# A change to a kernel

A Trainium2 kernel in Tile. Each change is traced through the code before it is run; then its result is given, and at the end why.

## The kernel

This version passes the check below. Parts that the changes do not touch are left out, as marked.

~~~python
from contextlib import ExitStack
import concourse.bass as bass
import concourse.tile as tile
from concourse import mybir
from concourse._compat import with_exitstack
from concourse.masks import make_identity
F32 = mybir.dt.float32
U32 = mybir.dt.uint32
U8 = mybir.dt.uint8
AF = mybir.ActivationFunctionType
ALU = mybir.AluOpType
AX = mybir.AxisListType
PSUM = bass.MemoryType.PSUM
P = 128
D = 256
B = 16
# ... lines 17 to 21 left out
ROWS = {}
# ... lines 23 to 30 left out
NALL = ROWS["bkv_main"][0]
def bc(ap, axis, n):
    u = ap.unsqueeze(axis)
    shape = list(u.shape)
    shape[axis] = n
    return u.to_broadcast(shape)
class Net:
    def __init__(self, ctx, tc, a, out, nb):
        self.ctx, self.tc, self.nc, self.a, self.out, self.nb = ctx, tc, tc.nc, a, out, nb
        self.turn = 0
    def evac(self, out, in_, eng=None):
        if eng is None:
            eng = "v" if self.turn % 2 else "s"
            self.turn += 1
        if eng == "v":
            self.nc.vector.tensor_copy(out, in_)
        else:
            self.nc.scalar.copy(out, in_)
    def setup(self):
        nc, tc, ctx, a = self.nc, self.tc, self.ctx, self.a
        self.cpool = cp = ctx.enter_context(tc.tile_pool(name="const", bufs=1))
        self.wpool = ctx.enter_context(tc.tile_pool(name="weights", bufs=1))
        self.x = [cp.tile([P, D], F32, tag=f"x{b}", name=f"x{b}") for b in range(self.nb)]
        nc.sync.dma_start(out=self.x[0], in_=a["x"][0])
        self.rows = cp.tile([P, NALL], F32, tag="rows", name="rows")
        nc.scalar.dma_start(out=self.rows, in_=a["rows"][0:NALL].partition_broadcast(P))
        for b in range(1, self.nb):
# ... lines 58 to 65 stand in the diff
        self.mask16 = self.consts[:, 4:8]
        self.iota8 = self.consts[:, 8:16]
        self.ident = cp.tile([P, P], F32, tag="ident", name="ident")
        make_identity(nc, self.ident)
        self.eps5 = cp.tile([P, 1], F32, tag="eps5", name="eps5")
        nc.gpsimd.memset(self.eps5, 1e-5)
        self.mhalf = cp.tile([P, 1], F32, tag="mhalf", name="mhalf")
        nc.gpsimd.memset(self.mhalf, -0.5)
        self.eps6 = cp.tile([P, 1], F32, tag="eps6", name="eps6")
        nc.gpsimd.memset(self.eps6, 1e-6)
        self.ones = cp.tile([P, P], F32, tag="ones", name="ones")
        nc.gpsimd.memset(self.ones, 1.0)
    def row(self, name):
        at, w = ROWS[name]
        return self.rows[:, at : at + w]
    def load(self, pool, name, tag):
        src = self.a[name]
        n = src.shape[1]
        t = pool.tile([P, n], F32, tag=tag, name=f"w_{name}")
        step = 2048
        for i, at in enumerate(range(0, n, step)):
            end = min(n, at + step)
            self.nc.sync.dma_start(out=t[:, at:end], in_=src[:, at:end])
        return t
    def rsqrt_pool(self, out, var, n):
        self.nc.gpsimd.tensor_tensor(out, var, self.eps5.to_broadcast([P, n]), ALU.add)
        self.nc.gpsimd.tensor_tensor(out, out, self.mhalf.to_broadcast([P, n]), ALU.pow)
    def ln(self, pool, bs, tag="xn", rsqrt=None):
# ... lines 94 to 96 left out
        mv = pool.tile([P, n, 2], F32, tag="ln_mv", name=f"mv{bs[0]}")
        for i, b in enumerate(bs):
            nc.vector.bn_stats(out=st[:, i, :], in_=self.x[b])
            nc.vector.bn_aggr(out=mv[:, i, :], in_=st[:, i, :])
        rs = pool.tile([P, n], F32, tag="ln_rs", name=f"rs{bs[0]}")
        if rsqrt:
            rsqrt(rs, mv[:, :, 1], n)
        else:
            sd = pool.tile([P, n], F32, tag="ln_sd", name=f"sd{bs[0]}")
            nc.scalar.activation(sd, mv[:, :, 1], AF.Sqrt, bias=self.eps5)
            nc.vector.reciprocal(rs, sd)
        xn = pool.tile([P, n, D], F32, tag=tag, name=f"xn{bs[0]}")
        for i, b in enumerate(bs):
            nc.vector.tensor_scalar(
                xn[:, i, :], self.x[b], mv[:, i, 0:1], rs[:, i : i + 1], ALU.subtract, ALU.mult
            )
        return xn
    def lnT(self, pool, psum, bs, ptag="tr", rsqrt=None):
        nc = self.nc
        xn = self.ln(pool, bs, rsqrt=rsqrt)
        n = len(bs)
        xT = pool.tile([P, 2, n * P], F32, tag="xnT", name=f"xnT{bs[0]}")
        for c in range(2):
            ps = psum.tile([P, 512], F32, tag=ptag, name=f"pxT{bs[0]}_{c}")
            for i in range(n):
                nc.tensor.transpose(
                    ps[:, i * P : (i + 1) * P], xn[:, i, c * P : (c + 1) * P], self.ident
                )
            self.evac(xT[:, c, :], ps[:, : n * P])
        return xn, xT
    def groups(self, n):
        return [list(range(at, min(at + n, self.nb))) for at in range(0, self.nb, n)]
    def transposes(self, psum, src, n, name, tag="tr"):
        ps = psum.tile([P, n, P], F32, tag=tag, name=name)
        for i in range(n):
            self.nc.tensor.transpose(ps[:, i, :], src(i), self.ident)
        return ps
    def rope_tables(self):
        nc = self.nc
        n = B * 4
        with self.tc.tile_pool(name="rope", bufs=1) as pool:
            self.cosT = self.cpool.tile([P, B, 4, 2], F32, tag="cosT", name="cosT")
            self.sinT = self.cpool.tile([P, B, 4, 2], F32, tag="sinT", name="sinT")
            pos = pool.tile([P, B, 2], F32, tag="pos", name="pos")
            nc.sync.dma_start(out=pos, in_=self.a["pos"])
            ang = pool.tile([P, B, 2, 2], F32, tag="ang", name="ang")
# ... lines 143 to 145 left out
            for shift, is_cos in ((TWO_PI / 4, True), (0.0, False)):
# ... lines 147 to 149 left out
                nc.vector.tensor_scalar(k, t, 1.0 / TWO_PI, MAGIC, ALU.mult, ALU.add)
                nc.vector.tensor_scalar(k, k, MAGIC, None, ALU.subtract)
                nc.vector.scalar_tensor_tensor(t, k, -TWO_PI_HI, t, ALU.mult, ALU.add)
                nc.vector.scalar_tensor_tensor(t, k, -TWO_PI_LO, t, ALU.mult, ALU.add)
# ... lines 154 to 156 left out
                s3 = s.rearrange("p (b q) -> p b q", b=B)
# ... lines 158 to 163 left out
    def l0_attn(self, w):
        nc, tc = self.nc, self.tc
        Wq = [w[:, s * 512 : (s + 1) * 512].rearrange("p (k n) -> p k n", k=2) for s in range(2)]
        Wk = [w[:, 1024 + s * D : 1024 + (s + 1) * D] for s in range(2)]
        Wv = w[:, 1536:1792]
        Wo = w[:, 1792:2304].rearrange("p (c n) -> p c n", c=2)
        with ExitStack() as es:
            op = es.enter_context(tc.tile_pool(name="l0o", bufs=1))
            xp = es.enter_context(tc.tile_pool(name="l0x", bufs=2))
            sp = es.enter_context(tc.tile_pool(name="l0s", bufs=2))
            ep = es.enter_context(tc.tile_pool(name="l0e", bufs=3))
            mm = es.enter_context(tc.tile_pool(name="l0mm", bufs=2, space=PSUM))
            sc = es.enter_context(tc.tile_pool(name="l0sc", bufs=1, space=PSUM))
            od = es.enter_context(tc.tile_pool(name="l0od", bufs=2, space=PSUM))
# ... lines 178 to 180 left out
            self.ones_of = c0[:, 6:262].rearrange("p (g r) -> p g r", g=8)
            self.spread = c0[:, 262:518].rearrange("p (c n) -> p c n", c=2)
            self.less = op.tile([P, 2, P], F32, tag="less", name="less")
            nc.gpsimd.tensor_tensor(self.less, bc(c0[:, 0:2], 2, P), bc(self.ones, 1, 2), ALU.mult)
# ... lines 185 to 187 left out
            groups = self.groups(4)
            parts = {}
            def rotate(gi, xT):
                qT, kT = self.l0_rotate(xp, sp, mm, groups[gi], xT, Wq, Wk)
                for i, b in enumerate(groups[gi]):
                    tok = slice(i * P, (i + 1) * P)
# ... lines 194 to 199 left out
            for b in range(self.nb):
                nxt = None
                if b + 1 < self.nb:
                    if b % 4 == 1 and b // 4 + 1 < len(groups):
                        ahead = self.lnT(xp, mm, groups[b // 4 + 1], ptag="mm")[1]
# ... lines 205 to 217 left out
    def l0_rotate(self, xp, sp, mm, bs, xT, Wq, Wk):
# ... lines 219 to 223 left out
            ps = mm.tile([P, 512], F32, tag="mm", name=f"pt{g}_{k}")
# ... lines 225 to 231 left out
        cT = self.ctxT[:, g : g + len(bs), :].rearrange("p b t -> p (b t)")
        qT = xp.tile([P, 2, n], F32, tag="qT", name=f"qT{g}")
        kT = xp.tile([P, 2, n], F32, tag="kT", name=f"kT{g}")
        for c in range(2):
            cols = slice(c * P, (c + 1) * P)
# ... lines 237 to 239 left out
                    ps = mm.tile([P, 512], F32, tag="mm", name=f"p{name}{g}_{c}_{s}")
# ... lines 241 to 250 left out
    def l0_blocks(self, sp, b, qT, kT):
# ... lines 252 to 258 left out
        now["mx"] = sp.tile([P, 32], F32, tag="mx", name=f"mx{b}")
        return now
    def l0_maxima(self, sp, sc, b, c, now):
        nc = self.nc
        S = sc.tile([P, 4, 4, P], F32, tag="s", name=f"S{b}_{c}")
        for j in range(4):
            rows = slice(32 * j, 32 * j + 32)
            nc.tensor.matmul(S[:, j], now["qT"][rows, c, :], now["kbd"][rows, c], start=True, stop=True)
        mx = now["mx"].rearrange("p (g i) -> p g i", i=4)
# ... lines 268 to 274 left out
        nc.gpsimd.tensor_copy(wide, bc(now["mx"], 1, 4))
        ps = mm.tile([P, P], F32, tag="mm", name=f"pmx{b}")
# ... lines 277 to 280 left out
    def l0_values(self, mm, b, now, vpad, Wv):
        nc = self.nc
        pv = mm.tile([P, 8, 4, 8], F32, tag="mm", name=f"pv{b}")
# ... lines 284 to 287 left out
    def l0_terms(self, ep, sc, b, c, now):
# ... lines 289 to 291 left out
        for j in range(4):
            rows = slice(32 * j, 32 * j + 32)
# ... lines 294 to 296 left out
        for j in range(4):
            rows = slice(32 * j, 32 * j + 32)
            nc.tensor.matmul(flat(T[:, j]), self.less[rows, c, :], flat(now["mxbd"][rows]), start=False, stop=True)
        E = ep.tile([P, 4, 4, P], F32, tag="E", name=f"E{b}_{c}")
# ... lines 301 to 303 left out
    def l0_heads(self, od, b, c, now, vpad):
# ... lines 305 to 307 left out
        o, E = now["o"], now["E"]
# ... lines 309 to 321 left out
    def l0_out(self, sp, mm, b, now, Wo):
        nc = self.nc
        o = now["o"]
        rs = sp.tile([P, P], F32, tag="rs", name=f"rs{b}")
        nc.vector.reciprocal(rs, o[:, 2, :])
        pr = mm.tile([P, 2, P], F32, tag="mm", name=f"pr{b}")
# ... lines 328 to 331 left out
        oT = sp.tile([P, 2, P], F32, tag="oT", name=f"oT{b}")
        nc.vector.tensor_tensor(oT, o[:, 0:2, :], rw, ALU.mult)
        nc.gpsimd.tensor_tensor(self.x[b], self.x[b], self.row("bout0"), ALU.add)
        py = mm.tile([P, D], F32, tag="mm", name=f"py{b}")
# ... lines 336 to 338 left out
    def project(self, sp, tr, mm, b, o, Wo, bias):
        nc = self.nc
        pT = self.transposes(tr, lambda i: o[:, i * P : (i + 1) * P], 2, f"poT{b}")
        oT = sp.tile([P, 2, P], F32, tag="oT", name=f"oT{b}")
        nc.scalar.copy(oT, pT)
        nc.gpsimd.tensor_tensor(self.x[b], self.x[b], self.row(bias), ALU.add)
        py = mm.tile([P, D], F32, tag="mm", name=f"py{b}")
        for c in range(2):
            nc.tensor.matmul(py, oT[:, c, :], Wo[:, c, :], start=c == 0, stop=c == 1)
        nc.vector.tensor_tensor(self.x[b], py, self.x[b], ALU.add)
    def l0_ffn(self, w):
        nc, tc = self.nc, self.tc
        Wq = w[:, 0:1024].rearrange("p (c n) -> p c n", c=2)
# ... lines 352 to 354 left out
        with ExitStack() as es:
            xp = es.enter_context(tc.tile_pool(name="f0x", bufs=2))
            sp = es.enter_context(tc.tile_pool(name="f0s", bufs=2))
            gp = es.enter_context(tc.tile_pool(name="f0g", bufs=8))
            hp = es.enter_context(tc.tile_pool(name="f0h", bufs=8))
            mm = es.enter_context(tc.tile_pool(name="f0mm", bufs=4, space=PSUM))
            rp = es.enter_context(tc.tile_pool(name="f0rp", bufs=3, space=PSUM))
            yp = es.enter_context(tc.tile_pool(name="f0yp", bufs=1, space=PSUM))
# ... lines 363 to 371 left out
                ps = mm.tile([P, 4, P], F32, tag="mm", name=f"fq{b}")
# ... lines 373 to 377 left out
                qT = sp.tile([P, 4, P], F32, tag="qT", name=f"fqT{b}")
# ... lines 379 to 382 left out
                ps = mm.tile([P, 4, P], F32, tag="mm", name=f"fh{b}_{q}")
# ... lines 384 to 407 left out
                        py = yp.tile([P, D], F32, tag="py", name=f"fy{b}")
# ... lines 409 to 414 left out
        for hp in range(2):
            ps = mm.tile([P, 512], F32, tag="mm", name=f"fs{b}_{hp}")
# ... lines 417 to 480 left out
        Wq = w[:, 0:4096].rearrange("p (c n) -> p c n", c=2)
        Wk = w[:, 4096:5120]
        Wv = w[:, 5120:6144]
        Wo = w[:, 6144:10240].rearrange("p (h n) -> p h n", h=16)
        scale = 1.0 / 128.0**0.5
# ... lines 486 to 507 left out
                kT = xp.tile([P, 8, n], F32, tag="kT", name=f"kT{bs[0]}")
                for h in range(8):
                    ps = mm.tile([P, 512], F32, tag="mm", name=f"pk{bs[0]}_{h}")
                    nc.tensor.matmul(ps[:, :n], Wk[:, h * P : (h + 1) * P], cT, start=True, stop=True)
                    self.evac(kT[:, h, :], ps[:, :n])
                qT = xp.tile([P, 16, n], F32, tag="qT", name=f"qT{bs[0]}", bufs=1)
                for h in range(16):
                    ps = mm.tile([P, 512], F32, tag="mm", name=f"pq{bs[0]}_{h}")
# ... lines 516 to 524 left out
                        ps = mm.tile([P, 512], F32, tag="mm", name=f"pv{b}_{s}")
# ... lines 526 to 529 left out
                    py = pop.tile([P, D], F32, tag="py", name=f"py{b}")
                    for grp in range(4):
                        S = mm.tile([P, 4, P], F32, tag="mm", name=f"S{b}_{grp}")
# ... lines 533 to 535 left out
                        E = sp.tile([P, 4, P], F32, tag="E", name=f"E{b}_{grp}")
                        nc.vector.tensor_tensor(E, S, bc(mb[:, b, :], 1, 4), ALU.add)
                        mx = sp.tile([P, 4], F32, tag="mx", name=f"mx{b}_{grp}")
                        nc.vector.tensor_reduce(mx, E, AX.X, ALU.max)
                        nc.vector.tensor_scalar(mx, mx, -BIG / 10, -scale, ALU.max, ALU.mult)
                        rs = sp.tile([P, 4], F32, tag="rs", name=f"rs{b}_{grp}")
# ... lines 542 to 551 left out
    def attend(self, sp, tr, pvp, py, b, grp, E, v, share, Wo):
        nc = self.nc
        pT = self.transposes(tr, lambda i: E[:, i, :], 4, f"pT{b}_{grp}")
        eT = sp.tile([P, 4, P], F32, tag="eT", name=f"eT{b}_{grp}")
        nc.vector.tensor_copy(eT, pT)
        po = pvp.tile([P, 4, P], F32, tag="po", name=f"po{b}_{grp}")
        for j in range(0, 4, share):
            nc.tensor.matmul(
                po[:, j : j + share, :].rearrange("p h q -> p (h q)"),
                v(4 * grp + j),
                eT[:, j : j + share, :].rearrange("p h q -> p (h q)"),
                start=True,
                stop=True,
            )
        oT = sp.tile([P, 4, P], F32, tag="oT", name=f"oT{b}_{grp}")
        self.evac(oT, po)
        for j in range(4):
            h = 4 * grp + j
            nc.tensor.matmul(py, oT[:, j, :], Wo[:, h, :], start=h == 0, stop=h == 15)
    def l1_ffn(self, w):
        nc, tc = self.nc, self.tc
        W = w[:, 0:12288].rearrange("p (e m c n) -> p e m c n", e=8, m=3, c=2)
# ... lines 574 to 576 left out
        with ExitStack() as es:
            op = es.enter_context(tc.tile_pool(name="f1o", bufs=1))
            xp = es.enter_context(tc.tile_pool(name="f1x", bufs=2))
            sp = es.enter_context(tc.tile_pool(name="f1s", bufs=2))
            tr = es.enter_context(tc.tile_pool(name="f1tr", bufs=2, space=PSUM))
# ... lines 582 to 584 left out
            groups = self.groups(4)
            ahead = self.lnT(xp, tr, groups[0])
            for gi, bs in enumerate(groups):
                _, xT = ahead
                if gi + 1 < len(groups):
                    ahead = self.lnT(xp, tr, groups[gi + 1])
                nb, n = len(bs), len(bs) * P
                probs = self.route(sp, mm, bs, xT, Wr)
                pT = tr.tile([8, 4, P], F32, tag="tr", name=f"prT{bs[0]}")
# ... lines 594 to 598 left out
                    ps = mm.tile([P, 512], F32, tag="mm", name=f"pbd{b}")
# ... lines 600 to 604 left out
                        ps = mm.tile([P, 512], F32, tag="mm", name=f"pu{bs[0]}_{e}_{m}")
# ... lines 606 to 612 left out
                        ps = mm.tile([P, 512], F32, tag="mm", name=f"pg{bs[0]}_{e}_{m}")
# ... lines 614 to 621 left out
                            ps = mm.tile([P, 2, D], F32, tag="mm", name=f"pd{b}_{e}")
# ... lines 623 to 630 left out
    def route(self, sp, mm, bs, xT, Wr):
        nc = self.nc
        g0, nb = bs[0], len(bs)
        small = lambda tag, dt=F32: sp.tile([P, nb, 8], dt, tag=tag, name=f"{tag}{g0}")
        ps = mm.tile([P, 4, 8], F32, tag="mm", name=f"pr{g0}")
# ... lines 636 to 669 left out
    def l2_attn(self, w):
        nc, tc = self.nc, self.tc
        Wq = w[:, 0:512].rearrange("p (c n) -> p c n", c=2)
        Wm = w[:, 512:1024]
        Wd = w[:, 1024:1536]
        Wo = w[:, 1536:2048].rearrange("p (c n) -> p c n", c=2)
        with ExitStack() as es:
            op = es.enter_context(tc.tile_pool(name="l2o", bufs=1))
            xp = es.enter_context(tc.tile_pool(name="l2x", bufs=2))
            sp = es.enter_context(tc.tile_pool(name="l2s", bufs=3))
            mm = es.enter_context(tc.tile_pool(name="l2mm", bufs=3, space=PSUM))
            tr = es.enter_context(tc.tile_pool(name="l2tr", bufs=3, space=PSUM))
            pvp = es.enter_context(tc.tile_pool(name="l2pv", bufs=2, space=PSUM))
# ... lines 683 to 690 left out
            ):
                for name, part in ((main, slice(0, 112)), (dca, slice(112, P))):
                    at, width = ROWS[name]
# ... lines 694 to 698 left out
            groups = self.groups(2)
            ahead = self.lnT(xp, tr, groups[0])
            for gi, bs in enumerate(groups):
                _, xT = ahead
                if gi + 1 < len(groups):
                    ahead = self.lnT(xp, tr, groups[gi + 1])
                nb = len(bs)
                qk = xp.tile([P, nb, 2, 16, 16], F32, tag="qk", name=f"qk{bs[0]}")
                v = xp.tile([P, nb, D], F32, tag="v", name=f"v{bs[0]}")
                for i, b in enumerate(bs):
                    pq = mm.tile([P, 512], F32, tag="mm", name=f"pq{b}")
# ... lines 710 to 716 left out
                    pk = mm.tile([P, 512], F32, tag="mm", name=f"pk{b}")
# ... lines 718 to 726 left out
    def norm_heads(self, sp, bs, qk, nw, nbi):
        nc = self.nc
        nb = len(bs)
# ... lines 730 to 735 left out
        sq = sp.tile([P, n, 16], F32, tag="nsq", name=f"nsq{bs[0]}", bufs=1)
# ... lines 737 to 739 left out
        nc.scalar.activation(r, r, AF.Sqrt, bias=self.eps6, scale=1.0 / 16)
# ... lines 741 to 745 left out
    def l2_batch(self, sp, mm, tr, pvp, b, qk, v, Wo):
        nc = self.nc
        qkf = qk.rearrange("p t h d -> p (t h d)")
        ps = self.transposes(tr, lambda i: qkf[:, i * P : (i + 1) * P], 4, f"pqkT{b}")
        qT = sp.tile([P, 2, P], F32, tag="qT", name=f"qT{b}", bufs=2)
        nc.scalar.copy(qT, ps[:, 0:2, :])
        kbd = sp.tile([P, 2, 4, P], F32, tag="kbd", name=f"kbd{b}", bufs=2)
        for c in range(2):
            nc.vector.tensor_tensor(kbd[:, c], bc(ps[:, 2 + c, :], 1, 4), bc(self.mask16, 2, P), ALU.mult)
        po = pvp.tile([P, 16, 16], F32, tag="po", name=f"po{b}")
        sets = (slice(0, 112), slice(112, P))
        for grp in range(4):
            c, j = grp // 2, grp % 2
            rows = slice(64 * j, 64 * j + 64)
            S = mm.tile([P, 4, P], F32, tag="mm", name=f"S{b}_{grp}")
            nc.tensor.matmul(
                S.rearrange("p h k -> p (h k)"),
                qT[rows, c, :],
                kbd[rows, c].rearrange("p h k -> p (h k)"),
# ... lines 765 to 767 left out
            mx = sp.tile([P, 2, 4], F32, tag="mx", name=f"mx{b}_{grp}")
            E = sp.tile([P, 4, P], F32, tag="E", name=f"E{b}_{grp}")
            for s, keys in enumerate(sets):
                nc.vector.tensor_reduce(mx[:, s, :], S[:, :, keys], AX.X, ALU.max)
            for s, keys in enumerate(sets):
                nc.vector.tensor_tensor(
                    E[:, :, keys], S[:, :, keys], bc(mx[:, s, :], 2, keys.stop - keys.start), ALU.subtract
                )
            nc.scalar.activation(E, E, AF.Exp, scale=0.25)
            rs = sp.tile([P, 2, 4], F32, tag="rs", name=f"rs{b}_{grp}")
            for s, keys in enumerate(sets):
                nc.vector.tensor_reduce(rs[:, s, :], E[:, :, keys], AX.X, ALU.add)
            nc.vector.reciprocal(rs, rs)
            for s, keys in enumerate(sets):
                nc.gpsimd.tensor_tensor(
                    E[:, :, keys], E[:, :, keys], bc(rs[:, s, :], 2, keys.stop - keys.start), ALU.mult
                )
            pT = self.transposes(tr, lambda i: E[:, i, :], 4, f"pT{b}_{grp}")
            eT = sp.tile([P, 4, P], F32, tag="eT", name=f"eT{b}_{grp}")
            nc.scalar.copy(eT, pT)
            for i in range(4):
                h = 4 * grp + i
                nc.tensor.matmul(po[:, h, :], eT[:, i, :], v[:, h * 16 : (h + 1) * 16], start=True, stop=True)
        o = sp.tile([P, D], F32, tag="o", name=f"o{b}")
        nc.scalar.copy(o, po.rearrange("p h d -> p (h d)"))
        self.project(sp, tr, mm, b, o, Wo, "bo2")
    def ternary(self, pool, psum, w, cols, parts, count):
        nc = self.nc
        n = len(cols)
        ab = pool.tile([P, n], F32, tag="ab", name=f"ab{cols[0][0]}")
        nc.gpsimd.memset(ab, 0.0)
        for i, ((at, end), p) in enumerate(zip(cols, parts)):
            nc.vector.tensor_reduce(ab[:p, i : i + 1], w[:p, at:end], AX.X, ALU.add, apply_absolute_value=True)
        tot = pool.tile([P, 1], F32, tag="tot", name=f"tot{cols[0][0]}")
        nc.vector.tensor_reduce(tot, ab, AX.X, ALU.add)
        ps = psum.tile([P, 512], F32, tag="mm", name=f"ptot{cols[0][0]}")
        nc.tensor.matmul(ps[:, 0:1], self.ones, tot, start=True, stop=True)
        s = pool.tile([P, 3], F32, tag="s", name=f"s{cols[0][0]}")
# ... lines 806 to 808 left out
        for i, ((at, end), p) in enumerate(zip(cols, parts)):
            W = w[:p, at:end]
            hi = pool.tile([P, end - at], F32, tag="hi", name=f"hi{at}")[:p]
            lo = pool.tile([P, end - at], F32, tag="lo", name=f"lo{at}")[:p]
            nc.vector.tensor_scalar(hi, W, s[:p, 1:2], s[:p, 0:1], ALU.is_gt, ALU.mult)
            nc.vector.tensor_scalar(lo, W, s[:p, 2:3], s[:p, 0:1], ALU.is_lt, ALU.mult)
            nc.vector.tensor_tensor(hi, hi, lo, ALU.subtract)
            nc.vector.tensor_tensor(hi, hi, W, ALU.subtract)
            nc.vector.tensor_tensor(W, W, hi, ALU.add)
    def l2_ffn(self, w):
# ... lines 819 to 821 left out
        chunks = [(at, min(P, H - at)) for at in range(0, H, P)]
        NC = len(chunks)
        with ExitStack() as es:
            xp = es.enter_context(tc.tile_pool(name="f2x", bufs=2))
            sp = es.enter_context(tc.tile_pool(name="f2s", bufs=2))
            tr = es.enter_context(tc.tile_pool(name="f2tr", bufs=2, space=PSUM))
            mm = es.enter_context(tc.tile_pool(name="f2mm", bufs=6, space=PSUM))
            groups = self.groups(4)
            ahead = self.lnT(xp, tr, groups[0])
            self.ternary(sp, mm, w, [(0, 2 * H)], [P], H * D)
            self.ternary(sp, mm, w, [(2 * H, 4 * H)], [P], H * D)
            o2 = 4 * H
            self.ternary(
                sp, mm, w, [(o2, o2 + 5 * D), (o2 + 5 * D, o2 + 6 * D)], [P, chunks[-1][1]], H * D
# ... lines 836 to 838 left out
            W2 = w[:, o2 : o2 + 6 * D].rearrange("p (k n) -> p k n", k=6)
            for gi, bs in enumerate(groups):
                _, xT = ahead
                if gi + 1 < len(groups):
                    ahead = self.lnT(xp, tr, groups[gi + 1])
                n = len(bs) * P
                gT = xp.tile([P, NC, n], F32, tag="gT", name=f"gT{bs[0]}")
                for k, (at, m) in enumerate(chunks):
                    p1 = mm.tile([P, 512], F32, tag="mm", name=f"p1_{bs[0]}_{k}")
                    p3 = mm.tile([P, 512], F32, tag="mm", name=f"p3_{bs[0]}_{k}")
                    for ps, Wx in ((p1, W1), (p3, W3)):
                        for c in range(2):
                            nc.tensor.matmul(
                                ps[:m, :n], Wx[:, c, at : at + m], xT[:, c, :], start=c == 0, stop=c == 1
                            )
                    nc.scalar.activation(gT[:m, k, :], p1[:m, :n], AF.Silu)
                    nc.vector.tensor_tensor(gT[:m, k, :], p3[:m, :n], gT[:m, k, :], ALU.mult)
                for i, b in enumerate(bs):
                    py = mm.tile([P, 512], F32, tag="mm", name=f"py{b}")
                    for k, (at, m) in enumerate(chunks):
                        nc.tensor.matmul(
                            py[:, :D], gT[:m, k, i * P : (i + 1) * P], W2[:m, k, :], start=k == 0, stop=k == NC - 1
                        )
                    nc.vector.tensor_tensor(self.x[b], py[:, :D], self.x[b], ALU.add)
    def l3_attn(self, w):
# ... lines 864 to 961 stand in the diff
        t3 = t.rearrange("p (k j) -> p k j", j=32)
        sc = pool.tile([P, nblk], F32, tag=f"{tag}sc", name=f"{tag}sc")
        nc.vector.tensor_reduce(sc, t3, AX.X, ALU.max, apply_absolute_value=True)
        nc.vector.tensor_scalar(sc, sc, 1.0 / 448.0, 1e-30, ALU.mult, ALU.max)
        rc = pool.tile([P, nblk], F32, tag=f"{tag}rc", name=f"{tag}rc")
        nc.vector.reciprocal(rc, sc)
        nc.vector.tensor_tensor(t3, t3, bc(rc, 2, 32), ALU.mult)
        m = pool.tile([P, n], F32, tag=f"{tag}m", name=f"{tag}m")
        nc.vector.tensor_scalar(m.bitcast(U32), t.bitcast(U32), 0x7F800000, None, ALU.bitwise_and)
        nc.vector.tensor_scalar(m, m, 2.0**-6, 1.5 * 2.0**20, ALU.max, ALU.mult)
        nc.vector.tensor_tensor(t, t, m, ALU.add)
        nc.vector.tensor_tensor(t, t, m, ALU.subtract)
        nc.gpsimd.tensor_tensor(t3, t3, bc(sc, 2, 32), ALU.mult)
    def l3_ffn(self, w):
        nc, tc = self.nc, self.tc
        with ExitStack() as es:
            op = es.enter_context(tc.tile_pool(name="f3o", bufs=1))
            xp = es.enter_context(tc.tile_pool(name="f3x", bufs=2))
            sp = es.enter_context(tc.tile_pool(name="f3s", bufs=2))
            tr = es.enter_context(tc.tile_pool(name="f3tr", bufs=3, space=PSUM))
            mm = es.enter_context(tc.tile_pool(name="f3mm", bufs=4, space=PSUM))
            W = [op.tile([P, 2, 1024], F32, tag=f"W{m}", name=f"W{m}") for m in range(2)]
            W.append(op.tile([P, 8, D], F32, tag="W2", name="W2"))
            for m in range(3):
                for q in range(2):
                    cols = w[:, m * 2048 + q * 1024 : m * 2048 + (q + 1) * 1024]
                    self.quantize(sp, cols, 32, "h")
                for r in range(0, 16, 4):
                    ps = self.transposes(
                        tr, lambda j: w[:, m * 2048 + (r + j) * P : m * 2048 + (r + j + 1) * P], 4, f"pW{m}_{r}"
                    )
                    if m < 2:
                        out = W[m][:, :, (r // 2) * P : (r // 2 + 2) * P].rearrange("p c (o k) -> p o c k", o=2)
                        self.evac(out, ps.rearrange("p (o c) k -> p o c k", o=2))
                    else:
                        o, k = r // 8, r % 8
                        self.evac(W[2][:, k : k + 4, o * P : (o + 1) * P], ps)
            for bs in self.groups(4):
                xn = self.ln(xp, bs)
                for i, b in enumerate(bs):
                    xq = xn[:, i, :]
                    self.quantize(sp, xq, 8, "x")
                    ps = self.transposes(tr, lambda j: xq[:, j * P : (j + 1) * P], 2, f"pxq{b}")
                    xT = sp.tile([P, 2, P], F32, tag="xT", name=f"xqT{b}")
                    nc.scalar.copy(xT, ps)
                    h = sp.tile([P, 1024], F32, tag="h", name=f"h{b}")
                    for s in range(2):
                        cols = slice(s * 512, (s + 1) * 512)
                        pg = mm.tile([P, 512], F32, tag="mm", name=f"pg{b}_{s}")
                        pu = mm.tile([P, 512], F32, tag="mm", name=f"pu{b}_{s}")
                        for ps, m in ((pg, 0), (pu, 1)):
                            for c in range(2):
                                nc.tensor.matmul(ps, xT[:, c, :], W[m][:, c, cols], start=c == 0, stop=c == 1)
                        nc.scalar.activation(h[:, cols], pg, AF.Silu)
                        nc.vector.tensor_tensor(h[:, cols], pu, h[:, cols], ALU.mult)
                    self.quantize(sp, h, 32, "h")
                    hT = sp.tile([P, 8, P], F32, tag="hT", name=f"hT{b}")
                    for s in range(2):
                        ps = self.transposes(tr, lambda j: h[:, (4 * s + j) * P : (4 * s + j + 1) * P], 4, f"phT{b}_{s}")
                        nc.scalar.copy(hT[:, 4 * s : 4 * s + 4, :], ps)
                    py = mm.tile([P, 512], F32, tag="mm", name=f"py{b}")
                    for k in range(8):
                        nc.tensor.matmul(py[:, :D], hT[:, k, :], W[2][:, k, :], start=k == 0, stop=k == 7)
                    nc.vector.tensor_tensor(self.x[b], py[:, :D], self.x[b], ALU.add)
                    nc.sync.dma_start(out=self.out[b], in_=self.x[b])
    def run(self):
        tc = self.tc
        self.setup()
        plan = [
            ("w_l0", "even", [self.l0_attn]), ("w_f0", "odd", [self.l0_ffn]),
            ("w_l1", "even", [self.l1_attn]), ("w_f1", "odd", [self.l1_ffn]),
            ("w_l2", "even", [self.l2_attn, self.l2_ffn]),
            ("w_l3", "odd", [self.l3_attn]), ("w_f3", "even", [self.l3_ffn]),
        ]
        loaded = []
        pools = [None, self.wpool]
        for i, (_, _, stages) in enumerate(plan):
            if i == 0:
                with tc.tile_pool(name="w0", bufs=1) as pool:
# ... lines 1041 to 1050 stand in the diff
def tile_net(ctx: ExitStack, tc: tile.TileContext, a, out, nb=B):
    Net(ctx, tc, a, out, nb).run()
def pack(np, i):
    def rows(w):
        k = w.shape[0] // P
        return w.reshape(k, P, w.shape[1]).transpose(1, 0, 2).reshape(P, -1)
    cat = lambda *x: np.ascontiguousarray(np.concatenate(x, axis=1))
    o = {}
    o["x"] = np.ascontiguousarray(i["x"])
    o["ctxT"] = np.ascontiguousarray(i["ctx_1024"].transpose(2, 0, 1).reshape(P, B * P))
    o["pos"] = np.ascontiguousarray(i["fside_BxSx2_0"].transpose(1, 0, 2))
    o["mask"] = np.ascontiguousarray(i["mask_BxS2_bf1"]).view(np.uint8).reshape(B * P)
    swap = np.arange(D) ^ 1
    wk0 = i["L0_xattn_Wkv"][:, :D]
    o["w_l0"] = cat(
        rows(i["L0_xattn_Wq"]), rows(i["L0_xattn_Wq"][:, swap]), wk0, wk0[:, swap],
        i["L0_xattn_Wkv"][:, D:], rows(i["L0_xattn_Wout"]),
    )
    r = np.arange(P) % 32
    j = np.arange(P) // 32
    c0 = np.zeros((P, 518), np.float32)
    for c in range(2):
# ... lines 1073 to 1075 left out
    for k in range(8):
        c, q = k // 4, k % 4
        c0[:, 6 + 32 * k + k : 6 + 32 * k + 32 : 8] = 1.0
        for g in range(4):
            at = 262 + c * P + 32 * g + 8 * q
            c0[32 * g + k, at : at + 8] = 1.0
    o["c0"] = c0
    kb = np.zeros((2, 64, 4, 2, P), np.float32)
    for s in range(2):
        kb[s, :, :, s, :] = i["L0_ffn_keys"][:, :, s, :].transpose(2, 0, 1)
    o["w_f0"] = cat(
        rows(i["L0_ffn_Wq"]), kb.reshape(P, 4 * 2 * P), rows(i["L0_ffn_e_down"].T), rows(i["L0_ffn_e_up"])
    )
    o["w_l1"] = cat(rows(i["L1_xattn_Wq"]), i["L1_xattn_Wk"], i["L1_xattn_Wv"], rows(i["L1_xattn_Wo"]))
    w1 = []
    for e in range(7):
        w1 += [rows(i["L1_ffn_Wup"][e]), rows(i["L1_ffn_Wgate"][e]), rows(i["L1_ffn_Wdown"][e])]
    w1 += [rows(i["L1_ffn_Wsu"]), rows(i["L1_ffn_Wsg"]), rows(i["L1_ffn_Wsd"]), rows(i["L1_ffn_Wr"])]
    for e, s in (("L1_ffn_bup", "L1_ffn_bsu"), ("L1_ffn_bgate", "L1_ffn_bsg")):
        both = np.concatenate([i[e], i[s][None]], axis=0)
        w1.append(both.reshape(8, 2, P).transpose(2, 0, 1).reshape(P, 16))
    o["w_f1"] = cat(*w1)
    o["bdown"] = np.ascontiguousarray(np.concatenate([i["L1_ffn_bdown"], i["L1_ffn_bsd"][None]], axis=0))
    def by_kind(kv):
        s = kv.shape[:-1]
        return kv.reshape(*s, 16, 2, 16).swapaxes(-3, -2).reshape(*s, 512)
    Wm = by_kind(np.concatenate([i["L2_xattn_Wk"], i["L2_xattn_Wv"]], axis=1))
    bm = by_kind(np.concatenate([i["L2_xattn_bk"], i["L2_xattn_bv"]]))
    w2t = np.zeros((6 * P, D), np.float32)
    w2t[:682] = i["L2_ffn_w2"].T
    o["w_l2"] = cat(
# ... lines 1107 to 1113 stand in the diff
        ("bout0", i["L0_xattn_bout"]), ("br", i["L1_ffn_br"]), ("gbias", i["L1_ffn_gate_bias"]),
        ("bq2", i["L2_xattn_bq"]), ("qn_w", i["L2_xattn_qn_w"]), ("kn_w", i["L2_xattn_kn_w"]),
        ("qn_b", i["L2_xattn_qn_b"]), ("kn_b", i["L2_xattn_kn_b"]), ("bo2", i["L2_xattn_bo"]),
        ("bkv_main", bm), ("bkv_dca", i["L2_xattn_bkv_dca"]),
        ("knd_w", i["L2_xattn_kn_dca_w"]), ("knd_b", i["L2_xattn_kn_dca_b"]),
# ... lines 1119 to 1125 stand in the diff
    c[ch, 4 + (ch % 64) // 16] = 1.0
    c[:, 8:16] = np.arange(8)
    o["consts"] = c
    return o
def kernel(**inputs):
    import numpy as np
    import concourse.bacc as bacc
    from concourse.bass_utils import run_bass_kernel_spmd as run
    arrays = pack(np, {k: np.asarray(v) for k, v in inputs.items()})
    nc = bacc.Bacc("TRN2", target_bir_lowering=False, num_devices=1)
    a = {
        k: nc.dram_tensor(f"in_{k}", v.shape, mybir.dt.from_np(v.dtype), kind="ExternalInput").ap()
        for k, v in arrays.items()
    }
    out = nc.dram_tensor("out", (B, P, D), F32, kind="ExternalOutput").ap()
    with tile.TileContext(nc) as tc:
        tile_net(tc, a, out)
    r = run(nc, [{f"in_{k}": v for k, v in arrays.items()}], core_ids=[0])
    return r.results[0]["out"]
~~~

## The check

Each version is built for the chip and then run in the instruction-level simulator with its race detector on. The run must end, and the outputs must be finite and agree with the reference within bounds. A version can fail by a data race, a semaphore race, a deadlock, NaN or inf, wrong values, a read of memory that it has not written, or a refusal by the build. The simulator fills memory that was never written with NaN and refuses most reads of bytes that still belong to an earlier tile. Tile gives a tile its slot at its first write; tiles of one tag take their slots in the order in which the code first writes them, while other ready work may be reordered; a deadlock over slots is found when the kernel is built.

## Change 1, to the kernel above

~~~diff
--- before.py
+++ after.py
@@ -58,8 +58,6 @@
             nc.sync.dma_start(out=self.x[b], in_=a["x"][b])
         self.ctxT = cp.tile([P, B, P], F32, tag="ctxT", name="ctxT")
         nc.scalar.dma_start(out=self.ctxT, in_=a["ctxT"].rearrange("p (b t) -> p b t", b=B))
-        self.colv = cp.tile([P, 2], F32, tag="colv", name="colv")
-        nc.scalar.dma_start(out=self.colv, in_=a["colv"])
         self.consts = cp.tile([P, 16], F32, tag="consts", name="consts")
         nc.scalar.dma_start(out=self.consts, in_=a["consts"])
         self.mask8 = self.consts[:, 0:4]
@@ -864,98 +862,157 @@
         nc, tc = self.nc, self.tc
         Wq = w[:, 0:4096].rearrange("p (c n) -> p c n", c=2)
         Wk = w[:, 4096:6144]
-        Wv = w[:, 6144:8192]
+        WvT = w[:, 6144:8192].rearrange("p (h c) -> p h c", h=16)
         Wo = w[:, 8192:12288].rearrange("p (h n) -> p h n", h=16)
         scale = 1.0 / 128.0**0.5
         with ExitStack() as es:
             op = es.enter_context(tc.tile_pool(name="l3o", bufs=1))
             xp = es.enter_context(tc.tile_pool(name="l3x", bufs=2))
-            sp = es.enter_context(tc.tile_pool(name="l3s", bufs=3))
-            mm = es.enter_context(tc.tile_pool(name="l3mm", bufs=2, space=PSUM))
-            tr = es.enter_context(tc.tile_pool(name="l3tr", bufs=2, space=PSUM))
-            pvp = es.enter_context(tc.tile_pool(name="l3pv", bufs=2, space=PSUM))
+            hp = es.enter_context(tc.tile_pool(name="l3h", bufs=8))
+            sp = es.enter_context(tc.tile_pool(name="l3s", bufs=2))
+            mm = es.enter_context(tc.tile_pool(name="l3mm", bufs=4, space=PSUM))
+            tr = es.enter_context(tc.tile_pool(name="l3tr", bufs=1, space=PSUM))
+            pvp = es.enter_context(tc.tile_pool(name="l3pv", bufs=1, space=PSUM))
             pop = es.enter_context(tc.tile_pool(name="l3po", bufs=1, space=PSUM))
-            gg = op.tile([P, 1], F32, tag="gg", name="gg")
-            nc.vector.tensor_tensor(gg, self.colv[:, 0:1], self.colv[:, 1:2], ALU.mult)
+            ssp = es.enter_context(tc.tile_pool(name="l3ss", bufs=1, space=PSUM))
+            ctx = op.tile([P, B, P], F32, tag="ctx", name="ctx")
+            nc.scalar.dma_start(out=ctx, in_=self.a["ctx"].rearrange("p (b c) -> p b c", b=B))
+            c3 = op.tile([P, 132], F32, tag="c3", name="c3")
+            nc.scalar.dma_start(out=c3, in_=self.a["c3"])
+            ones_of = c3[:, 0:128].rearrange("p (r n) -> p r n", r=4)
+            gains = op.tile([P, 2, P], F32, tag="gains", name="gains")
+            nc.scalar.dma_start(
+                out=gains.rearrange("p t d -> p (t d)"), in_=self.a["gains"].partition_broadcast(P)
+            )
+            nc.vector.tensor_tensor(gains[:, 0], gains[:, 0], gains[:, 1], ALU.mult)
+            spread = op.tile([P, 4, P], F32, tag="spread", name="spread")
+            nc.vector.tensor_tensor(spread, bc(gains[:, 0], 1, 4), bc(c3[:, 128:132], 2, P), ALU.mult)
+            for h in range(0, 16, 2):
+                ps = mm.tile([P, 2, D], F32, tag="mm", name=f"pw{h}")
+                for k in range(2):
+                    nc.tensor.matmul(ps[:, k], WvT[:, h + k], Wo[:, h + k], start=True, stop=True)
+                self.evac(Wo[:, h : h + 2], ps)
             groups = self.groups(2)
-            ahead = self.lnT(xp, tr, groups[0])
+            def squares(r, n):
+                at = 6144 + r % 2 * 1024
+                return w[:, at : at + 4 * n].rearrange("p (j n) -> p j n", j=4)
+            def project(gi):
+                bs = groups[gi]
+                g, nb, n = bs[0], len(bs), len(bs) * P
+                cT = self.ctxT[:, g : g + nb, :].rearrange("p b t -> p (b t)")
+                xT = self.lnT(xp, tr, bs, rsqrt=self.rsqrt_pool)[1]
+                yield
+                ps_ss = ssp.tile([P, n], F32, tag="ss", name=f"pssk{g}")
+                ks, qs = [], []
+                for r in range(4):
+                    k = hp.tile([P, 4, n], F32, tag="k", name=f"k{g}_{r}")
+                    sq = squares(r, n)
+                    for j in range(0, 4, 2):
+                        ps = mm.tile([P, 2, n], F32, tag="mm", name=f"pk{g}_{r}_{j}")
+                        for l in range(2):
+                            h = 4 * r + j + l
+                            nc.tensor.matmul(ps[:, l], Wk[:, h * P : (h + 1) * P], cT, start=True, stop=True)
+                        nc.scalar.copy(k[:, j : j + 2], ps)
+                        nc.gpsimd.tensor_tensor(sq[:, j : j + 2], k[:, j : j + 2], k[:, j : j + 2], ALU.mult)
+                    for j in range(4):
+                        nc.tensor.matmul(
+                            ps_ss[32 * j : 32 * j + 32, :], ones_of[:, r, :], sq[:, j], start=r == 0, stop=r == 3
+                        )
+                    ks.append(k)
+                    if r % 2:
+                        yield
+                rT = sp.tile([P, n], F32, tag="rT", name=f"rT{g}", bufs=1)
+                nc.vector.tensor_scalar(rT, ps_ss, 1.0 / P, 1e-5, ALU.mult, ALU.add)
+                nc.gpsimd.tensor_tensor(rT, rT, self.mhalf.to_broadcast([P, n]), ALU.pow)
+                ps_ss = ssp.tile([P, n], F32, tag="ss", name=f"pssq{g}")
+                for r in range(4):
+                    q = hp.tile([P, 4, n], F32, tag="q", name=f"q{g}_{r}")
+                    sq = squares(r, n)
+                    for j in range(0, 4, 2):
+                        ps = mm.tile([P, 2, n], F32, tag="mm", name=f"pq{g}_{r}_{j}")
+                        for l in range(2):
+                            h = 4 * r + j + l
+                            for c in range(2):
+                                nc.tensor.matmul(
+                                    ps[:, l], Wq[:, c, h * P : (h + 1) * P], xT[:, c, :], start=c == 0, stop=c == 1
+                                )
+                        nc.vector.tensor_copy(q[:, j : j + 2], ps)
+                        nc.scalar.activation(sq[:, j : j + 2], ps, AF.Square)
+                    for j in range(4):
+                        nc.tensor.matmul(
+                            ps_ss[32 * j : 32 * j + 32, :], ones_of[:, r, :], sq[:, j], start=r == 0, stop=r == 3
+                        )
+                    qs.append(q)
+                    if r % 2 == 0:
+                        pb = [mm.tile([P, 2, n], F32, tag="mm", name=f"pb{g}_{r}_{j}") for j in range(4)]
+                        for l in range(2):
+                            for j in range(4):
+                                rows = slice(32 * j, 32 * j + 32)
+                                nc.tensor.matmul(
+                                    pb[j][:, l], spread[rows, r + l, :], rT[rows, :], start=True, stop=True
+                                )
+                        for l in range(2):
+                            for j in range(4):
+                                kk = ks[r + l][:, j]
+                                nc.vector.tensor_tensor(kk, pb[j][:, l], kk, ALU.mult)
+                    yield
+                sT = sp.tile([P, n], F32, tag="sT", name=f"sT{g}", bufs=1)
+                nc.vector.tensor_scalar(sT, ps_ss, 1.0 / P, 1e-5, ALU.mult, ALU.add)
+                nc.gpsimd.tensor_tensor(sT, sT, self.mhalf.to_broadcast([P, n]), ALU.pow)
+                ps = tr.tile([P, nb, 4, 32], F32, tag="tr", name=f"psT{g}")
+                for i in range(nb):
+                    nc.tensor.transpose(
+                        ps[:, i].rearrange("p j r -> p (j r)"), sT[:, i * P : (i + 1) * P], self.ident
+                    )
+                sc = sp.tile([P, nb, 2, 4, 4], F32, tag="sc", name=f"sc{g}")
+                for s, f in enumerate((scale, -scale)):
+                    nc.vector.tensor_scalar_mul(
+                        sc[:, :, s], ps[:, :, :, 0:4].rearrange("p i j r -> p i r j"), f
+                    )
+                result[gi] = (ks, qs, sc)
+                yield
+            result = {}
+            for _ in project(0):
+                pass
             for gi, bs in enumerate(groups):
-                _, xT = ahead
-                if gi + 1 < len(groups):
-                    ahead = self.lnT(xp, tr, groups[gi + 1])
-                nb, n = len(bs), len(bs) * P
-                pss = pop.tile([P, nb, 16], F32, tag="pss", name=f"pss{bs[0]}")
-                qT = op.tile([P, 16, n], F32, tag="qT", name=f"qT{bs[0]}")
-                for h in range(16):
-                    ps = mm.tile([P, 512], F32, tag="mm", name=f"pq{bs[0]}_{h}")
-                    for c in range(2):
-                        nc.tensor.matmul(
-                            ps[:, :n], Wq[:, c, h * P : (h + 1) * P], xT[:, c, :], start=c == 0, stop=c == 1
-                        )
-                    nc.vector.tensor_copy(qT[:, h, :], ps[:, :n])
-                    sq = sp.tile([P, n], F32, tag="sq", name=f"sq{bs[0]}_{h}", bufs=2)
-                    nc.scalar.activation(sq, ps[:, :n], AF.Square)
-                    for i in range(nb):
-                        nc.tensor.matmul(
-                            pss[:, i, h : h + 1], sq[:, i * P : (i + 1) * P], self.ones[:, 0:1], start=True, stop=True
-                        )
-                ss = sp.tile([P, 2, nb, 16], F32, tag="ss", name=f"ss{bs[0]}", bufs=2)
-                nc.vector.tensor_copy(ss[:, 0], pss)
-                k = op.tile([P, nb, 16, P], F32, tag="k", name=f"k{bs[0]}")
-                for i, b in enumerate(bs):
-                    for s in range(4):
-                        cols = slice(s * 512, (s + 1) * 512)
-                        heads = slice(4 * s, 4 * s + 4)
-                        ps = mm.tile([P, 4, P], F32, tag="mm", name=f"pk{b}_{s}")
-                        nc.tensor.matmul(
-                            ps.rearrange("p h d -> p (h d)"), self.ctxT[:, b, :], Wk[:, cols], start=True, stop=True
-                        )
-                        nc.vector.tensor_copy(k[:, i, heads, :], ps)
-                        sq = sp.tile([P, 4, P], F32, tag="E", name=f"sqk{b}_{s}")
-                        nc.scalar.activation(sq, ps, AF.Square)
-                        nc.vector.tensor_reduce(ss[:, 1, i, heads], sq, AX.X, ALU.add)
-                nc.scalar.activation(ss, ss, AF.Sqrt, bias=self.eps5, scale=1.0 / P)
-                nc.vector.reciprocal(ss, ss)
-                qs = sp.tile([P, 2, nb, 16], F32, tag="qs", name=f"qs{bs[0]}", bufs=2)
-                nc.vector.tensor_scalar_mul(qs[:, 0], ss[:, 0], scale)
-                nc.vector.tensor_scalar_mul(qs[:, 1], ss[:, 0], -scale)
-                for i in range(nb):
-                    nc.gpsimd.tensor_tensor(k[:, i], k[:, i], bc(ss[:, 1, i, :], 2, P), ALU.mult)
+                ks, qs, sc = result.pop(gi)
+                more = project(gi + 1) if gi + 1 < len(groups) else iter(())
                 for i, b in enumerate(bs):
                     tok = slice(i * P, (i + 1) * P)
-                    kT = op.tile([P, 16, P], F32, tag="kT", name=f"kT{b}")
-                    v = op.tile([P, 16, P], F32, tag="v", name=f"v{b}")
-                    for s in range(4):
-                        heads = slice(4 * s, 4 * s + 4)
-                        ps = self.transposes(tr, lambda j: k[:, i, 4 * s + j, :], 4, f"pkT{b}_{s}")
-                        nc.vector.tensor_scalar_mul(kT[:, heads, :], ps, gg)
-                        ps = mm.tile([P, 4, P], F32, tag="mm", name=f"pv{b}_{s}")
-                        nc.tensor.matmul(
-                            ps.rearrange("p h d -> p (h d)"), self.ctxT[:, b, :], Wv[:, s * 512 : (s + 1) * 512],
-                            start=True, stop=True,
-                        )
-                        nc.scalar.copy(v[:, heads, :], ps)
                     py = pop.tile([P, D], F32, tag="py", name=f"py{b}")
-                    for grp in range(4):
-                        S = mm.tile([P, 4, P], F32, tag="mm", name=f"S{b}_{grp}")
+                    for r in range(4):
+                        S = mm.tile([P, 4, P], F32, tag="mm", name=f"S{b}_{r}")
                         for j in range(4):
-                            h = 4 * grp + j
-                            nc.tensor.matmul(S[:, j, :], qT[:, h, tok], kT[:, h, :], start=True, stop=True)
-                        mx = sp.tile([P, 4], F32, tag="mx", name=f"mx{b}_{grp}")
+                            nc.tensor.matmul(S[:, j, :], qs[r][:, j, tok], ks[r][:, j, tok], start=True, stop=True)
+                        mx = sp.tile([P, 4], F32, tag="mx", name=f"mx{b}_{r}", bufs=4)
                         nc.vector.tensor_reduce(mx, S, AX.X, ALU.max)
-                        nc.vector.tensor_tensor(mx, mx, qs[:, 1, i, 4 * grp : 4 * grp + 4], ALU.mult)
-                        rs = sp.tile([P, 4], F32, tag="rs", name=f"rs{b}_{grp}")
-                        E = sp.tile([P, 4, P], F32, tag="E", name=f"E{b}_{grp}")
+                        nc.vector.tensor_tensor(mx, mx, sc[:, i, 1, r], ALU.mult)
+                        rs = sp.tile([P, 4], F32, tag="rs", name=f"rs{b}_{r}", bufs=4)
+                        E = sp.tile([P, 4, P], F32, tag="E", name=f"E{b}_{r}", bufs=3)
                         for j in range(4):
-                            h = 4 * grp + j
                             nc.scalar.activation(
-                                E[:, j, :], S[:, j, :], AF.Exp, bias=mx[:, j : j + 1], scale=qs[:, 0, i, h : h + 1],
+                                E[:, j, :], S[:, j, :], AF.Exp, bias=mx[:, j : j + 1], scale=sc[:, i, 0, r, j : j + 1],
                                 accum_out=rs[:, j : j + 1],
                             )
                         nc.vector.reciprocal(rs, rs)
                         nc.gpsimd.tensor_tensor(E, E, bc(rs, 2, P), ALU.mult)
-                        self.attend(sp, tr, pvp, py, b, grp, E, lambda h: v[:, h, :], 1, Wo)
+                        next(more, None)
+                        pT = self.transposes(tr, lambda j: E[:, j, :], 4, f"pT{b}_{r}")
+                        eT = sp.tile([P, 4, P], F32, tag="eT", name=f"eT{b}_{r}")
+                        nc.vector.tensor_copy(eT, pT)
+                        po = pvp.tile([P, 4, P], F32, tag="po", name=f"po{b}_{r}")
+                        nc.tensor.matmul(
+                            po.rearrange("p h q -> p (h q)"), ctx[:, b, :], eT.rearrange("p h q -> p (h q)"),
+                            start=True, stop=True,
+                        )
+                        oT = sp.tile([P, 4, P], F32, tag="oT", name=f"oT{b}_{r}")
+                        self.evac(oT, po)
+                        for j in range(4):
+                            h = 4 * r + j
+                            nc.tensor.matmul(py, oT[:, j, :], Wo[:, h, :], start=h == 0, stop=h == 15)
                     nc.vector.tensor_tensor(self.x[b], py, self.x[b], ALU.add)
+                for _ in more:
+                    pass
     def quantize(self, pool, t, nblk, tag):
         nc = self.nc
         n = nblk * 32
@@ -1041,10 +1098,14 @@
                     loaded = [self.load(pool, *plan[0][:2]), self.load(self.wpool, *plan[1][:2])]
                     self.rope_tables()
                     self.l0_attn(loaded[0])
-                pools[0] = self.ctx.enter_context(tc.tile_pool(name="weights0", bufs=1))
+                even = self.ctx.enter_context(ExitStack())
+                pools[0] = even.enter_context(tc.tile_pool(name="weights0", bufs=1))
             else:
                 for stage in stages:
                     stage(loaded[i])
+            if i == 4:
+                even.close()
+                pools[0] = self.ctx.enter_context(tc.tile_pool(name="weights2", bufs=1))
             if i + 2 < len(plan):
                 loaded.append(self.load(pools[i % 2], *plan[i + 2][:2]))
 @with_exitstack
@@ -1107,7 +1168,8 @@
         rows(i["L2_xattn_Wq"]), Wm, i["L2_xattn_Wkv_dca"], rows(i["L2_xattn_Wo"]),
         rows(i["L2_ffn_w1"].T), rows(i["L2_ffn_w3"].T), rows(w2t),
     )
-    o["w_l3"] = cat(rows(i["L3_xattn_Wq"]), i["L3_xattn_Wk"], i["L3_xattn_Wv"], rows(i["L3_xattn_Wo"]))
+    wvT = i["L3_xattn_Wv"].reshape(P, 16, P).transpose(2, 1, 0).reshape(P, 16 * P)
+    o["w_l3"] = cat(rows(i["L3_xattn_Wq"]), i["L3_xattn_Wk"], wvT, rows(i["L3_xattn_Wo"]))
     o["w_f3"] = cat(rows(i["L3_ffn_gate_w"]), rows(i["L3_ffn_up_w"]), rows(i["L3_ffn_down_w"]))
     row = np.zeros(NROW, np.float32)
     for name, v in (
@@ -1119,7 +1181,13 @@
     ):
         row[ROWS[name][0] : ROWS[name][0] + len(v)] = v
     o["rows"] = row
-    o["colv"] = np.ascontiguousarray(np.stack([i["L3_xattn_gq"], i["L3_xattn_gk"]], axis=1))
+    o["gains"] = np.concatenate([i["L3_xattn_gq"], i["L3_xattn_gk"]]).astype(np.float32)
+    o["ctx"] = np.ascontiguousarray(i["ctx_1024"].transpose(1, 0, 2).reshape(P, B * P))
+    c3 = np.zeros((P, 132), np.float32)
+    for r in range(4):
+        c3[:, 32 * r + r] = 1.0
+        c3[np.arange(P) % 32 == r, 128 + r] = 1.0
+    o["c3"] = c3
     c = np.zeros((P, 16), np.float32)
     ch = np.arange(P)
     c[ch, (ch % 32) // 8] = 1.0
~~~

### Trace

**Step 1. The diff, hunk by hunk.**
- setup: the `colv` tile and its load go.
- l3_attn pools: `hp` (bufs=8) is added. `sp` goes to 2 buffers. PSUM becomes mm 4, tr 1, pv 1, po 1, ss 1.
- l3_attn prelude: loads `ctx`, `c3`, `gains`; builds `spread`; folds Wv into Wo in place.
- l3_attn body: the generator `project` makes k, q, their square sums and `sc`. The group loop draws from it with `next(more, None)`.
- run: `weights0` closes after i == 4 and `weights2` opens.
- pack: transposed Wv; new `gains`, `ctx`, `c3`; no `colv`.

**Step 2. Does any reader of a removed name remain?** In the printed lines `colv` was read only by the old `gg` line, which is gone. The inputs are built from `arrays.items()`, so `a["ctx"]`, `a["c3"]` and `a["gains"]` exist as (128,2048), (128,132) and (256,). Each tile matches its source, and the loads precede the reads.

**Step 3. Does PSUM fit?** 4+1+1+1+1 = 8 banks. Every tile is at most 2 KiB: `[P, 2, 256]`, `[P, 4, 128]` and `[P, 512]` fill a bank exactly; `ps_ss`, `py` and `psT` take 1 KiB. This is exactly eight.

**Step 4. Does SBUF fit?** Bytes per partition:
- Constants: x 16384, ctxT 8192, ident and ones 1024, cos and sin 1024, small tiles about 160. `rows` is at most about 848 floats, 3392, if the norm rows are 16 wide. About 30176.
- Odd weights: w_f1 is 12288+14+32 = 12334 columns, 49344 bytes with padding, unless w_f0 is wider (its width is not printed).
- weights2: 6144 columns, 24576.
- op: 8192+528+1024+2048 = 11792.
- xp: about 4224 × 2 = 8448.
- hp: 2 tags × 8 × 4096 = 65536.
- sp: 1024+1024+512+256+6144+4096+4096 = 17152.

The sum is about 207024. The Trainium skill gives about 208 KiB usable, 212992, which leaves roughly 5.8 KiB. Keeping the 40960-byte `weights0` would have overrun. The margin rests on two widths not printed, so a small doubt remains.

**Step 5. Is closing `weights0` in order?** It is opened after `with ... "w0"` ends, and every stage pool opened later has closed when `even.close()` runs at i == 4. It is therefore the top pool. Its last tenant w_l2 is read by l2_attn and l2_ffn, both already issued. w_f3 loads into `pools[0]`, now `weights2`, and Tile orders that DMA after the releases. The l3 stage uses `loaded[5]` in the odd pool, which is untouched.

**Step 6. Is the in-place fold right?** `wvT` is (d, h, c), so `matmul(ps[:, k], WvT[:, h + k], Wo[:, h + k])` gives sum over d of Wv[c,h,d]·Wo[h,d,n]. For h=0, then 6, then 14, `evac(Wo[:, h : h + 2], ps)` overwrites only the two heads both matmuls have just read. It depends on `ps`, so the order holds.

**Step 7. Does the scratch in `w` clobber live data?** `squares` covers 6144 + (r%2)·1024, 1024 columns: 6144..7168 for r=0 and 2, 7168..8192 for r=1 and 3. This is exactly the WvT range, whose only readers are the fold matmuls. Wk ends at 6144 and Wo begins at 8192. Both accesses go through the tile `w`, so the first square waits for the fold, and r=2 waits for r=0's reduction matmuls.

**Step 8. Do the four groups in `ps_ss` disturb each other?** Output `32*j : 32*j + 32` is quadrant j with M=32. start is r==0, stop r==3. Per the Trainium skill, a first matmul clears bits only over the bank and the quadrants written, and column tiles may share a bank on disjoint partitions. The other matmuls interleaved write other banks. All 128 partitions get data, with zeros in rows 4..31 of each quadrant, since `c3[:, 32*r + r] = 1`. Head h=4r+j lands in row 32j+r. The pow then sees at least 1e-5, so the idle rows become about 316, finite.

**Step 9. The `spread` matmuls: do row tiles collide in a bank?** For r=0, l=0, row tile j writes `pb[j]`, a separate bank per j; l=1 returns to the same bank with the same row tile. Within one `r`, different row tiles never share a bank. Value: spread[p, r+l, d] is gain[d] where p%32 == r+l, so `pb[j][d, t]` = gain[d]·rT[32j+r+l, t], the factor for head 4(r+l)+j, multiplied into `ks[r + l][:, j]`. With r=0 and 2 all four k tiles are scaled once. Each vector multiply has one PSUM input.

**Step 10. Can the slots lock?** `pb` takes all four mm buffers. First writes go j=0..3, and the readers need only `rT` and `ks`, produced earlier, so nothing inside waits for a later mm tile. S before it is read by the max and Exp issued before `next(more, None)`. For `ss`, `pssk` is released by the `rT` line before `pssq` is written. For `tr`, psT and lnT tiles are read at once. k and q: group gi holds 4 and project(gi+1) takes 4, total 8; project(gi+2) starts after group gi's last use. rT and sT with one buffer are consumed inside their own trip.

**Step 11. Do the yields match?** Yields: 1 after lnT, 2 in the k loop, 4 in the q loop, 1 at the end: 8. Draws: 2 batches × 4 = 8, the last reaching `result[gi] = (ks, qs, sc)`. Trip 0 is filled by `for _ in project(0)`; a middle trip pops what the previous one stored; trip 7 gets `iter(())`.

**Step 12. Scales.** `psT` is [t, i, 4, 32] with column 32j+r; taking `0:4` and permuting to (i, r, j) fills `sc[:, :, s]`, so `sc[:, i, 0, r, j:j+1]` is head 4r+j. The output is positive for s=0, negative for s=1, so the bias is minus scale times the maximum. The view has three free dims, as the four-dimensional operand layout allows. Gpsimd operands (`k`, `sq`, `rT`, `sT`, E) all lie in SBUF.

**Step 13. Output.** `ctx` is (key, b, c), so `po` is the weighted context [c, head, q], and `oT` times folded Wo accumulates over h=0..15 in `py`'s own bank, which no interleaved work touches. The algebra equals the former form.

**Step 14. Weighing.** No fault was found. The riskiest new access is the scratch written into `w[:, 6144:8192]`, closed by the fold being the only reader of `WvT` through the same tracked tile. The residual risk is the SBUF margin, with `rows` and w_f0 not fully printed. A pass is forecast.

Verdict before the run: it passes the check (chance of passing: 80 in 100).

### Result

The version passed the check. It also gave the right result on a Trainium2 chip.

## Why change 1 passed

A near version deadlocked:

~~~text
DeadlockException: Deadlock detected!
Tile xn8_16410 (needed by I-16411, InstTensorScalarPtr from kernel.py::108) is waiting for a slot of tag 'xn' of pool 'l3x' (bufs=2); all of that tag's slots are held by xn4_15484, xn6_15947.
Tile mv12_17328 (needed by I-17330, InstBNStatsAggregate from kernel.py::98) is waiting for a slot of tag 'ln_mv' of pool 'l3x' (bufs=2); all of that tag's slots are held by mv10_16865, mv8_16402.
Tile k2_2_15126 (needed by I-15130, InstTensorCopy from kernel.py::915) is waiting for a slot of tag 'k' of pool 'l3h' (bufs=6); all of that tag's slots are held by k0_0_14806, k0_1_14821, k0_2_14836, k0_3_14851, k2_0_15065, k2_1_15080.
[cut]
~~~

From that version to this one:

~~~diff
--- before.py
+++ after.py
@@ -869,5 +869,5 @@
             op = es.enter_context(tc.tile_pool(name="l3o", bufs=1))
             xp = es.enter_context(tc.tile_pool(name="l3x", bufs=2))
-            hp = es.enter_context(tc.tile_pool(name="l3h", bufs=6))
+            hp = es.enter_context(tc.tile_pool(name="l3h", bufs=8))
             sp = es.enter_context(tc.tile_pool(name="l3s", bufs=2))
             mm = es.enter_context(tc.tile_pool(name="l3mm", bufs=4, space=PSUM))
@@ -1099,8 +1099,12 @@
                     self.rope_tables()
                     self.l0_attn(loaded[0])
-                pools[0] = self.ctx.enter_context(tc.tile_pool(name="weights0", bufs=1))
+                even = self.ctx.enter_context(ExitStack())
+                pools[0] = even.enter_context(tc.tile_pool(name="weights0", bufs=1))
             else:
                 for stage in stages:
                     stage(loaded[i])
+            if i == 4:
+                even.close()
+                pools[0] = self.ctx.enter_context(tc.tile_pool(name="weights2", bufs=1))
             if i + 2 < len(plan):
                 loaded.append(self.load(pools[i % 2], *plan[i + 2][:2]))
~~~

The deciding rule comes from the code and the message: every tile of one tag that is still to be read must have a slot. Likely the easiest place to break is tag `k` of pool `l3h`. `next(more, None)` runs `project(gi + 1)` while the current pair is still being attended. The second and third draws fall in the first batch, at r=1 and r=2, and write the next group's four `k` tiles. The second batch still reads all four old ones in `ks[r][:, j, tok]`. Eight must live together, and `bufs=8` on `l3h` gives eight.

The near version had 6. Its message shows `k2_2` waiting while `k0_0` to `k0_3`, `k2_0` and `k2_1` hold every slot. The old tiles wait for second-batch S matmuls, which come later in the code. Likely those S tiles cannot get an `mm` slot behind the `pk` tiles waiting to be copied into `k2_2`. The `xn8` and `mv12` waits likely follow from that stall; the message does not print the whole cycle.

Two more slots on tags `k` and `q` cost 2·2·4096 = 16384 bytes. `even.close()` pays for them: w_l1 is 10240 columns, 40960 bytes, and w_f3 is 6144, 24576 bytes, a saving of 16384. Eight slots without that close were not run.

The trace in hindsight. The forecast was right. Step 10 decided it, with "group gi holds 4 and project(gi+1) takes 4, total 8", and step 11's eight draws against eight yields fix when those tiles are written. Step 4's sum of 207024 recounts, but it rests on the unprinted w_f0 width and row widths; the pass settles that the build found room. The pass and the chip run also settle, for this program, the scratch in `w[:, 6144:8192]` (step 7) and the quadrant sums (step 8).

To carry over. When a generator prefetches the next group's tiles inside the current group's loop, count the tiles of each tag that later code still reads plus those already being written, and compare the sum with `bufs`.
